# A change to a kernel

A Trainium2 kernel in raw Bass. Each change is traced through the code before it is run; then its result is given, and at the end why.

## The inputs

From the reference program:

~~~python
kernel_name = 'mk_gnn_resnorm_d2_gnn_r8_0943e0'
~~~

The reference program's inputs, by name, type and shape:

~~~text
x: float32 [12500, 64]
src: int32 [200000]
dst: int32 [200000]
edge_attr_32: float32 [200000, 32]
L0_gnn_u: float32 [1]
L0_gnn_W1f: float32 [96, 128]
L0_gnn_b1f: float32 [128]
L0_gnn_W2f: float32 [128, 64]
L0_gnn_b2f: float32 [64]
L0_gnn_W1p: float32 [96, 128]
L0_gnn_b1p: float32 [128]
L0_gnn_W2p: float32 [128, 64]
L0_gnn_b2p: float32 [64]
L0_gnn_Wc1: float32 [128, 128]
L0_gnn_bc1: float32 [128]
L0_gnn_Wc2: float32 [128, 64]
L0_gnn_bc2: float32 [64]
L1_gnn_Wl0: float32 [64, 64]
L1_gnn_bl0: float32 [64]
L1_gnn_Wr0: float32 [64, 64]
L1_gnn_Wl1: float32 [64, 64]
L1_gnn_bl1: float32 [64]
L1_gnn_Wr1: float32 [64, 64]
~~~

## The kernel

This version passes the check below. Parts that the changes do not touch are left out, as marked.

~~~python
from contextlib import ExitStack
import concourse.bass as bass
from concourse import mybir
F32 = mybir.dt.float32
I32 = mybir.dt.int32
ALU = mybir.AluOpType
ACT = mybir.ActivationFunctionType
AX_X = mybir.AxisListType.X
P = 128
N = 12500
E = 200000
D = 64
DE = 32
H = 128
TILES = 4
GROUP = TILES * P
GROUPS = -(-E // GROUP)
LAST = E - GROUP
OVERLAP = (GROUPS - 1) * GROUP - LAST
PAIRS = (GROUPS - 1) // 2
W = 64
NW = N + W
CH = 500
CP, CQ = 125, 4
CHUNKS = N // CH
ROWS = 12800
ZCOLS = ROWS * D // P
LOADS = [98, 98, 98, GROUPS - 3 * 98]
EPS_LN = 1e-5
EPS_NORM = 1e-12
SLOPE = 0.01
def build(nc, x, src, dst, ea, W1f, b1f, W2f, b2f, W1p, b1p, W2p, b2p, Wc1, bc1, Wc2, bc2,
          Wl0, bl0, Wr0, Wl1, bl1, Wr1, out):
    Ap = nc.dram_tensor("Ap", [N, H], F32).ap()
    Af = nc.dram_tensor("Af", [NW, H], F32).ap()
    future = [nc.dram_tensor(f"future{q}", [ROWS, D], F32).ap() for q in range(TILES)]
    x1T = nc.dram_tensor("x1T", [CHUNKS, D, CH], F32).ap()
    h1T = nc.dram_tensor("h1T", [CHUNKS, D, CH], F32).ap()
    x1 = nc.dram_tensor("x1", [N, D], F32).ap()
    h1 = nc.dram_tensor("h1", [N, D], F32).ap()
    ctx = ExitStack()
    with ctx:
        def sb(name, shape, dt=F32):
            return ctx.enter_context(nc.sbuf_tensor(name, shape, dt))
        stage = [ExitStack()]
        def tmp(name, shape, dt=F32):
            return stage[0].enter_context(nc.sbuf_tensor(name, shape, dt))
# ... lines 48 to 50 left out
        def ps(name, shape):
            return ctx.enter_context(nc.psum_tensor(name, shape, F32))
        def sem(name):
            return ctx.enter_context(nc.semaphore(name))
# ... lines 55 to 61 left out
        mean = sb("mean", [D, D])
        window = sb("window", [P, W])
        window_i = sb("window_i", [P, W], I32)
        dump = sb("dump", [P, 1])
        dump_i = sb("dump_i", [P, 1], I32)
# ... lines 67 to 81 left out
        blcol = sb("blcol", [D, 2])
        src_i = sb("src_i", [P, GROUPS, TILES], I32)
        rel0 = sb("rel0", [P, GROUPS, TILES])
        rel = sb("rel", [P, GROUPS, TILES])
        base0 = sb("base0", [1, GROUPS])
        base = sb("base", [1, GROUPS])
        base_i = sb("base_i", [1, GROUPS], I32)
        gidx = sb("gidx", [P, 2, TILES], I32)
        rounds_i = sb("rounds_i", [1, 1], I32)
        s_const = sem("s_const")
        s_weights = sem("s_weights")
        s_iota = sem("s_iota")
        def weight_loads(sp):
            loads = [
# ... lines 96 to 121 left out
        span = acc[0:98, 5 * big + 8:5 * big + 12]
        spans = cnt[0:1, 0:GROUPS]
        widest = cnt[0:1, 1000:1001]
        widest_i = cnt[0:1, 1001:1002].bitcast(I32)
        more_i = cnt[0:1, 1002:1003].bitcast(I32)
        lastrows = LOADS[3]
        parts = [(0, 98, 0, 3), (0, lastrows, 3, 4)]
        s_idx = sem("s_idx")
        s_float = sem("s_float")
        s_ext = sem("s_ext")
        s_rel = sem("s_rel")
        s_turn = sem("s_turn")
        s_turned = sem("s_turned")
        s_rowt = sem("s_rowt")
        s_row = sem("s_row")
        with nc.Block() as block:
            @block.sync
            def _(sp):
                n = 0
                for name, a, to in (("dst", dst, dst_g), ("src", src, src_g)):
                    g0 = 0
                    for c, size in enumerate(LOADS):
                        full = size - (c == 3)
                        sp.dma_start(to[0:full, c, :], a[g0 * GROUP:(g0 + full) * GROUP].rearrange(
                            "(g e) -> g e", e=GROUP)).then_inc(s_idx, 16)
                        g0 += size
                        n += 16
                    sp.dma_start(to[lastrows - 1:lastrows, 3, :],
                                 a[LAST:E].rearrange("(g e) -> g e", e=GROUP)).then_inc(s_idx, 16)
                    n += 16
                w = weight_loads(sp)
                sp.wait_ge(s_weights, w)
            @block.gpsimd
            def _(pool):
                nc.gpsimd.memset(ident[:, :], 0.0).then_inc(s_iota, 1)
                nc.gpsimd.memset(ident2[:, :], 0.0).then_inc(s_iota, 1)
                nc.gpsimd.memset(triu[:, :], 1.0).then_inc(s_iota, 1)
                nc.gpsimd.memset(ones[:, :], 1.0).then_inc(s_const, 1)
                nc.gpsimd.memset(mean[:, :], 1.0 / D).then_inc(s_const, 1)
                nc.gpsimd.memset(eps[:, :], EPS_LN).then_inc(s_const, 1)
                nc.gpsimd.iota(window_i[:, :], pattern=[[1, W]], base=0, channel_multiplier=0).then_inc(s_iota, 1)
                nc.gpsimd.iota(dump_i[:, :], pattern=[[0, 1]], base=N, channel_multiplier=1).then_inc(s_iota, 1)
                pool.wait_ge(s_iota, 5)
                nc.gpsimd.affine_select(out=ident[:, :], in_=ident[:, :], compare_op=ALU.not_equal, fill=1.0,
                                        base=0, pattern=[[-1, P]], channel_multiplier=1).then_inc(s_const, 1)
                nc.gpsimd.affine_select(out=ident2[:, :], in_=ident2[:, :], compare_op=ALU.not_equal, fill=2.0,
                                        base=0, pattern=[[-1, P]], channel_multiplier=1).then_inc(s_const, 1)
                nc.gpsimd.affine_select(out=triu[:, :], in_=triu[:, :], compare_op=ALU.is_ge, fill=0.0,
                                        base=0, pattern=[[1, P]], channel_multiplier=-1).then_inc(s_const, 1)
                nc.gpsimd.tensor_copy(window[:, :], window_i[:, :]).then_inc(s_const, 1)
                nc.gpsimd.tensor_copy(dump[:, :], dump_i[:, :]).then_inc(s_const, 1)
            @block.vector
            def _(dve):
                dve.wait_ge(s_idx, 16 * 10)
                for p0, p1, c0, c1 in parts:
                    dve.tensor_copy(dst_f[p0:p1, c0:c1, :], dst_g[p0:p1, c0:c1, :]).then_inc(s_float, 1)
                    dve.tensor_copy(src_f[p0:p1, c0:c1, :], src_g[p0:p1, c0:c1, :]).then_inc(s_float, 1)
                dve.wait_ge(s_float, 4)
                for p0, p1, c0, c1 in parts:
                    dve.tensor_reduce(low[p0:p1, c0:c1], dst_f[p0:p1, c0:c1, :], AX_X, ALU.min).then_inc(s_ext, 1)
                    dve.tensor_reduce(high[p0:p1, c0:c1], dst_f[p0:p1, c0:c1, :], AX_X, ALU.max).then_inc(s_ext, 1)
                dve.wait_ge(s_ext, 4)
                for c in range(4):
                    dve.tensor_scalar(rel_f[0:LOADS[c], c, :], dst_f[0:LOADS[c], c, :], low[0:LOADS[c], c:c + 1],
                                      None, ALU.subtract).then_inc(s_rel, 1)
                for p0, p1, c0, c1 in parts:
                    dve.tensor_tensor(span[p0:p1, c0:c1], high[p0:p1, c0:c1], low[p0:p1, c0:c1],
                                      ALU.subtract).then_inc(s_rel, 1)
                k = 0
                g0 = 0
                for c, size in enumerate(LOADS):
                    for to in (rel0, src_i):
                        dve.wait_ge(s_turn, k + 1)
                        t = bank[k % 2][:, 0:TILES * size].rearrange("p (q g) -> p q g", q=TILES)
                        dve.tensor_copy(to[:, g0:g0 + size, :].rearrange("p g q -> p q g"), t).then_inc(s_turned, 1)
                        k += 1
                    g0 += size
                dve.wait_ge(s_turned, 8)
                dve.memset(rel0[0:OVERLAP // TILES, GROUPS - 1, :], -1.0e6)
                dve.wait_ge(s_rowt, 1)
                dve.tensor_copy(base0[:, :], bank[2][0:1, 0:GROUPS])
                dve.tensor_copy(spans, bank[3][0:1, 0:GROUPS]).then_inc(s_row, 1)
                dve.wait_ge(s_row, 1)
                dve.tensor_reduce(widest, spans, AX_X, ALU.max).then_inc(s_row, 1)
                dve.wait_ge(s_row, 2)
                dve.tensor_copy(widest_i, widest).then_inc(s_row, 1)
                dve.wait_ge(s_row, 3)
                dve.tensor_single_scalar(more_i, widest_i, W.bit_length() - 1, ALU.logical_shift_right).then_inc(s_row, 1)
                dve.wait_ge(s_row, 4)
                dve.tensor_scalar(rounds_i[:, :], more_i, 1, None, ALU.add).then_inc(s_row, 1)
            @block.tensor
            def _(pe):
                pe.wait_ge(s_const, 8)
                pe.wait_ge(s_rel, 6)
                k = 0
                for c, size in enumerate(LOADS):
                    for frm in (rel_f, src_f):
                        if k >= 2:
                            pe.wait_ge(s_turned, k - 1)
                        for q in range(TILES):
                            v = frm[0:size, c, :].rearrange("g (p q) -> g q p", q=TILES)
                            last = pe.transpose(bank[k % 2][:, q * size:(q + 1) * size], v[:, q, :],
                                                ident[0:size, 0:size])
                        last.then_inc(s_turn, 1)
                        k += 1
                g0 = 0
                for c, size in enumerate(LOADS):
                    pe.transpose(bank[2][0:1, g0:g0 + size], low[0:size, c:c + 1], ident[0:size, 0:size])
                    last = pe.transpose(bank[3][0:1, g0:g0 + size], span[0:size, c:c + 1], ident[0:size, 0:size])
                    g0 += size
                last.then_inc(s_rowt, 1)
        xin = sb("xin", [CP, 2, CQ * D])
        chunkT = tmp("chunkT", [D, 2, CH])
        table = tmp("table", [CP, 2, CQ, 2 * H])
        x_c = x.rearrange("(c p q) d -> c p (q d)", p=CP, q=CQ)
        Ap_c = Ap.rearrange("(c p q) h -> c p q h", p=CP, q=CQ)
        Af_c = Af[0:N, :].rearrange("(c p q) h -> c p q h", p=CP, q=CQ)
        sA_x = [sem(f"sA_x{b}") for b in range(2)]
        sA_store = [sem(f"sA_store{b}") for b in range(2)]
        sA_zero = sem("sA_zero")
        sA_zeroed = sem("sA_zeroed")
        sA_t = sem("sA_t")
        sA_T = sem("sA_T")
        sA_h = sem("sA_h")
        sA_tab = sem("sA_tab")
        with nc.Block() as block:
            @block.sync
            def _(sp):
                for c in range(CHUNKS):
                    b = c % 2
                    if c >= 2:
                        sp.wait_ge(sA_t, c - 1)
                    sp.dma_start(xin[:, b, :], x_c[c]).then_inc(sA_x[b], 16)
            @block.scalar
            def _(act):
                for c in range(CHUNKS):
                    act.wait_ge(sA_t, c + 1)
                    if c >= 2:
                        act.wait_ge(sA_h, c - 1)
                    act.copy(chunkT[:, c % 2, :], bank[c % 2][0:D, 0:CH]).then_inc(sA_T, 1)
            @block.tensor
            def _(pe):
                for l in range(2):
                    pe.transpose(bank[6][:, l * D:(l + 1) * D], wlr[:, l, :], ident[0:D, 0:D])
                for c in range(CHUNKS + 1):
                    if c < CHUNKS:
                        b = c % 2
                        pe.wait_ge(sA_x[b], 16 * (c // 2 + 1))
                        if c >= 2:
                            pe.wait_ge(sA_T, c - 1)
                        for q in range(CQ):
                            last = pe.transpose(bank[b][0:D, q * CP:(q + 1) * CP],
                                                xin[:, b, q * D:(q + 1) * D], ident[0:CP, 0:CP])
                        last.then_inc(sA_t, 1)
                    if c >= 1:
                        k = c - 1
                        b = k % 2
                        pe.wait_ge(sA_T, k + 1)
                        if k >= 2:
                            pe.wait_ge(sA_tab, 2 * (k - 1))
                        for q in range(CQ):
                            last = pe.matmul(bank[2 + 2 * b + q // 2][0:CP, (q % 2) * 256:(q % 2) * 256 + 256],
                                             chunkT[:, b, q * CP:(q + 1) * CP], w1x[:, :], start=True, stop=True)
                        last.then_inc(sA_h, 1)
            @block.vector
            def _(dve):
                dve.memset(acc[:, :], 0.0).then_inc(sA_zero, 1)
                dve.memset(cnt[:, :], 0.0)
                dve.tensor_copy(rel[:, :, :], rel0[:, :, :])
                dve.tensor_copy(base[:, :], base0[:, :])
                dve.wait_ge(sA_h, 1)
                dve.tensor_copy(wlrT[:, :, :], bank[6][:, 0:2 * D].rearrange("p (l d) -> p l d", l=2))
                for c in range(CHUNKS):
                    b = c % 2
                    dve.wait_ge(sA_h, c + 1)
                    if c >= 2:
                        dve.wait_ge(sA_store[b], 32 * (c // 2))
                    for h in range(2):
                        dve.tensor_tensor(
                            table[:, b, 2 * h:2 * h + 2, :],
                            bank[2 + 2 * b + h][0:CP, :].rearrange("p (q n) -> p q n", q=2),
                            b1row[0:CP, :].unsqueeze(1).to_broadcast([CP, 2, 2 * H]), ALU.add).then_inc(sA_tab, 1)
            @block.gpsimd
            def _(pool):
                pool.wait_ge(sA_zero, 1)
                for q in range(TILES):
                    pool.dma_start(future[q].rearrange("(p r) d -> p (r d)", p=P), acc[:, 0:ZCOLS]).then_inc(sA_zeroed, 16)
                pool.dma_start(Af[N:NW, :], acc[0:W, 0:H]).then_inc(sA_zeroed, 16)
                for c in range(CHUNKS):
                    b = c % 2
                    pool.wait_ge(sA_tab, 2 * (c + 1))
                    pool.dma_start(Ap_c[c], table[:, b, :, 0:H]).then_inc(sA_store[b], 16)
                    pool.dma_start(Af_c[c], table[:, b, :, H:2 * H]).then_inc(sA_store[b], 16)
                pool.wait_ge(sA_zeroed, 16 * (TILES + 1))
                pool.wait_ge(sA_store[0], 32 * ((CHUNKS + 1) // 2))
                pool.wait_ge(sA_store[1], 32 * (CHUNKS // 2))
        next_stage()
        rounds = nc.values_load(rounds_i[0:1, 0:1], min_val=1, max_val=N // W + 1)
        srcm = tmp("srcm", [P, GROUPS, TILES])
        inwin = tmp("inwin", [P, GROUPS, TILES])
        comb = tmp("comb", [P, 2, TILES, DE + W])
        wwin = tmp("wwin", [DE + W, 2, H])
        gbuf = tmp("gbuf", [P, 2, TILES, H])
        skey = tmp("skey", [P, 2, TILES])
        equal = tmp("equal", [P, 2, TILES, P])
        later = tmp("later", [P, 2, TILES])
        away = tmp("away", [P, 2, TILES])
        pick = tmp("pick", [P, 2, TILES])
        sidx = tmp("sidx", [P, 2, TILES], I32)
        featT = tmp("featT", [DE + W, 2, GROUP])
        hidf = tmp("hidf", [H, 2, GROUP])
        msg = tmp("msg", [P, 2, TILES, D])
        sbuf = tmp("sbuf", [P, 2, TILES, D])
        pre = tmp("pre", [P, 2, GROUP])
        hidp = tmp("hidp", [P, 2, GROUP])
        psR, psT, psF, psP, psM, psD, psS = bank[0:7]
        edge_sems = {}
        def esem(name):
            edge_sems[name] = sem(name)
            return edge_sems[name]
        s_prep = esem("s_prep")
        s_wedge = esem("s_wedge")
        s_ea = [esem(f"s_ea{b}") for b in range(2)]
        s_win = [esem(f"s_win{b}") for b in range(2)]
        s_gat = [esem(f"s_gat{b}") for b in range(2)]
        s_sc = [esem(f"s_sc{q}") for q in range(TILES)]
        s_open = esem("s_open")
        s_scdone = esem("s_scdone")
        s_gidx = esem("s_gidx")
        s_sm = esem("s_sm")
        s_oh = esem("s_oh")
        s_eu = esem("s_eu")
        s_away = esem("s_away")
        s_pick = esem("s_pick")
        s_sidx = esem("s_sidx")
        s_msb = esem("s_msb")
        s_pre = esem("s_pre")
        s_acc = esem("s_acc")
        s_stk = esem("s_stk")
        s_slope = esem("s_slope")
        s_hf = esem("s_hf")
        s_hp = esem("s_hp")
        s_sb = esem("s_sb")
        s_R = esem("s_R")
        s_T = esem("s_T")
        s_F = esem("s_F")
        s_P = esem("s_P")
        s_M = esem("s_M")
        s_D = esem("s_D")
        s_S = esem("s_S")
        def over_groups(eng, step, first=0):
            step(0, 0, 0, True)
            step(1, 0, 1, True)
            with eng.Fori(1, PAIRS) as i:
                step(2 * i, i, 0, False)
                step(2 * i + 1, i, 1, False)
            step(GROUPS - 1, PAIRS, 0, False)
        def final(g):
            return isinstance(g, int) and g == GROUPS - 1
        def windows(dve, done):
            dve.tensor_scalar(base_i[:, :], base[:, :], float(N), None, ALU.min).then_inc(done, 1)
        def next_windows(dve):
            dve.tensor_scalar(rel[:, :, :], rel[:, :, :], -float(W), None, ALU.add)
            dve.tensor_scalar(base[:, :], base[:, :], float(W), None, ALU.add)
        ea_main = ea[0:(GROUPS - 1) * GROUP, :].rearrange("(g p q) f -> g p q f", p=P, q=TILES)
        ea_last = ea[LAST:E, :].rearrange("(p q) f -> p q f", q=TILES)
        window_b = window[:, :].unsqueeze(1).to_broadcast([P, TILES, W])
        with nc.Fori(0, rounds):
            with nc.Block() as block:
                @block.sync
                def _(sp):
                    for b in range(2):
                        sp.dma_start(wwin[0:DE, b, :], W1f[D:D + DE, :]).then_inc(s_wedge, 16)
                    sp.wait_ge(s_prep, 4)
                    def step(g, pair, b, early):
                        if not early:
                            sp.wait_ge(s_T, g - 1)
                        sp.dma_start(comb[:, b, :, 0:DE], ea_last if final(g) else ea_main[g]).then_inc(s_ea[b], 16)
                        row = sp.value_load(base_i[0:1, g:g + 1] if isinstance(g, int)
                                            else base_i[0:1, bass.DynSlice(g, 1)], min_val=0, max_val=N)
                        if not early:
                            sp.wait_ge(s_F, g - 1)
                        sp.dma_start(wwin[DE:DE + W, b, :], Af[bass.DynSlice(row, W), :]).then_inc(s_win[b], 16)
                    over_groups(sp, step)
                @block.gpsimd
                def _(pool):
                    def gathers(b):
                        for q in range(TILES):
                            pool.indirect_dma_start(
                                out=gbuf[:, b, q, :], out_offset=None, in_=Ap[:, :],
                                in_offset=bass.IndirectOffsetOnAxis(ap=gidx[:, b, q:q + 1], axis=0)).then_inc(s_gat[b], 16)
                    pool.wait_ge(s_gidx, 1)
                    gathers(0)
                    def step(g, pair, b, early):
                        if not final(g):
                            if not (isinstance(g, int) and g == 0):
                                pool.wait_ge(s_pre, g)
                            pool.wait_ge(s_gidx, g + 2)
                            pool.sem_inc(s_open, 1)
                            gathers(1 - b)
                        if not (isinstance(g, int) and g == 0):
                            for q in range(TILES):
                                pool.wait_ge(s_sc[q], 16 * g)
                        pool.wait_ge(s_sidx, g + 1)
                        pool.wait_ge(s_sb, g + 1)
                        pool.sem_inc(s_scdone, 1)
                        for q in range(TILES):
                            pool.indirect_dma_start(
                                out=future[q][:, :],
                                out_offset=bass.IndirectOffsetOnAxis(ap=sidx[:, b, q:q + 1], axis=0),
                                in_=sbuf[:, b, q, :], in_offset=None, compute_op=ALU.add).then_inc(s_sc[q], 16)
                    over_groups(pool, step)
                    for q in range(TILES):
                        pool.wait_ge(s_sc[q], 16 * GROUPS)
                @block.vector
                def _(dve):
                    windows(dve, s_prep)
                    dve.tensor_single_scalar(inwin[:, :, :], rel[:, :, :], 0.0, ALU.is_ge).then_inc(s_prep, 1)
                    dve.tensor_scalar(srcm[:, :, :], src_i[:, :, :], dump[:, 0:1], None, ALU.subtract).then_inc(s_prep, 1)
                    dve.wait_ge(s_prep, 3)
                    dve.scalar_tensor_tensor(out=inwin[:, :, :], in0=rel[:, :, :], scalar=float(W), in1=inwin[:, :, :],
                                             op0=ALU.is_lt, op1=ALU.mult).then_inc(s_prep, 1)
                    dve.wait_ge(s_prep, 4)
                    dve.tensor_tensor(srcm[:, :, :], srcm[:, :, :], inwin[:, :, :], ALU.mult).then_inc(s_prep, 1)
                    dve.wait_ge(s_prep, 5)
                    dve.tensor_scalar(srcm[:, :, :], srcm[:, :, :], dump[:, 0:1], None, ALU.add).then_inc(s_prep, 1)
                    dve.tensor_copy(gidx[:, 0, :], src_i[:, 0, :]).then_inc(s_gidx, 1)
                    dve.wait_ge(s_prep, 6)
                    def col(t, g):
                        return t[:, g, :] if isinstance(g, int) else t[:, bass.DynSlice(g, 1), :].rearrange("p a q -> p (a q)")
                    def add_sums(g):
                        at = dve.value_load(base_i[0:1, g:g + 1] if isinstance(g, int)
                                            else base_i[0:1, bass.DynSlice(g, 1)], min_val=0, max_val=N)
                        if not (isinstance(g, int) and g == 0):
                            dve.wait_ge(s_acc, 2 * g)
                        dve.wait_ge(s_S, g + 1)
                        v = acc[:, bass.DynSlice(at, W)]
                        dve.tensor_tensor(v, v, psS[:, 0:W], ALU.add).then_inc(s_acc, 1)
                        v = cnt[:, bass.DynSlice(at, W)]
                        dve.tensor_tensor(v, v, psS[0:D, W:2 * W], ALU.add).then_inc(s_acc, 1)
                    def step(g, pair, b, early):
                        if not final(g):
                            dve.tensor_copy(gidx[:, 1 - b, :], col(src_i, g + 1)).then_inc(s_gidx, 1)
                        if not early:
                            dve.wait_ge(s_R, g - 1)
                        dve.tensor_copy(skey[:, b, :], col(srcm, g)).then_inc(s_sm, 1)
                        if not early:
                            dve.wait_ge(s_S, g - 1)
                        dve.tensor_tensor(comb[:, b, :, DE:DE + W], window_b,
                                          col(rel, g).unsqueeze(2).to_broadcast([P, TILES, W]),
                                          ALU.is_equal).then_inc(s_oh, 1)
                        dve.wait_ge(s_sm, g + 1)
                        dve.tensor_scalar(away[:, b, :], skey[:, b, :], dump[:, 0:1], None, ALU.subtract).then_inc(s_away, 1)
                        if not early:
                            dve.wait_ge(s_D, g - 1)
                        dve.wait_ge(s_R, g + 1)
                        for q in range(TILES):
                            dve.scalar_tensor_tensor(out=equal[:, b, q, :], in0=psR[:, q * P:(q + 1) * P],
                                                     scalar=skey[:, b, q:q + 1], in1=triu[:, :],
                                                     op0=ALU.is_equal, op1=ALU.mult,
                                                     accum_out=later[:, b, q:q + 1]).then_inc(s_eu, 1)
                        if not (isinstance(g, int) and g == 0):
                            add_sums(g - 1)
                        dve.wait_ge(s_away, g + 1)
                        dve.wait_ge(s_eu, 4 * g + 4)
                        dve.scalar_tensor_tensor(out=pick[:, b, :], in0=later[:, b, :], scalar=1.0, in1=away[:, b, :],
                                                 op0=ALU.is_equal, op1=ALU.mult).then_inc(s_pick, 1)
                        if not early:
                            dve.wait_ge(s_scdone, g)
                        dve.wait_ge(s_pick, g + 1)
                        dve.tensor_scalar(sidx[:, b, :], pick[:, b, :], dump[:, 0:1], None, ALU.add).then_inc(s_sidx, 1)
                        dve.wait_ge(s_slope, g + 1)
                        dve.tensor_tensor(hidf[:, b, :], hidf[:, b, :], psF[:, :], ALU.max).then_inc(s_hf, 1)
                        dve.wait_ge(s_gat[b], 64 * pair + 64)
                        dve.wait_ge(s_P, g + 1)
                        dve.tensor_tensor(pre[:, b, :], psP[:, :], gbuf[:, b, :, :].rearrange("p q h -> p (q h)"),
                                          ALU.add).then_inc(s_pre, 1)
                        dve.wait_ge(s_M, g + 1)
                        dve.tensor_tensor(msg[:, b, :, :], psM[:, 0:TILES * D].rearrange("p (q d) -> p q d", q=TILES),
                                          b2frow[:, :].unsqueeze(1).to_broadcast([P, TILES, D]),
                                          ALU.add).then_inc(s_msb, 1)
                        dve.wait_ge(s_pre, g + 1)
                        dve.scalar_tensor_tensor(out=hidp[:, b, :], in0=pre[:, b, :], scalar=SLOPE, in1=pre[:, b, :],
                                                 op0=ALU.mult, op1=ALU.max).then_inc(s_hp, 1)
                    over_groups(dve, step)
                    add_sums(GROUPS - 1)
                    next_windows(dve)
                @block.scalar
                def _(act):
                    def step(g, pair, b, early):
                        if not early:
                            act.wait_ge(s_P, g - 1)
                        act.wait_ge(s_T, g + 1)
                        act.copy(featT[:, b, :], psT[0:DE + W, :]).then_inc(s_stk, 1)
                        if not early:
                            act.wait_ge(s_M, g - 1)
                        act.wait_ge(s_F, g + 1)
                        act.activation(hidf[:, b, :], psF[:, :], ACT.Copy, scale=SLOPE).then_inc(s_slope, 1)
                        if not early:
                            act.wait_ge(s_scdone, g)
                        act.wait_ge(s_D, g + 1)
                        act.copy(sbuf[:, b, :, :], psD[:, 0:TILES * D].rearrange("p (q d) -> p q d", q=TILES)).then_inc(s_sb, 1)
                    over_groups(act, step)
                @block.tensor
                def _(pe):
# ... lines 527 to 537 left out
                    pe.wait_ge(s_wedge, 32)
                    def step(g, pair, b, early):
                        first = isinstance(g, int) and g == 0
                        if not first:
# ... lines 542 to 546 left out
                        last.then_inc(s_R, 1)
                        pe.wait_ge(s_ea[b], 16 * pair + 16)
                        if not first:
                            pe.wait_ge(s_stk, g)
# ... lines 551 to 554 left out
                        if not first:
                            sums(g - 1, 1 - b)
                        pe.wait_ge(s_win[b], 16 * pair + 16)
                        if not first:
                            pe.wait_ge(s_hf, g)
# ... lines 560 to 582 left out
                    over_groups(pe, step)
                    sums(GROUPS - 1, 0)
            for s in edge_sems.values():
                nc.sync.sem_clear(s)
# ... lines 587 to 601 left out
        out_c = out.rearrange("(c p q) d -> c p (q d)", p=CP, q=CQ)
        sC_in = [sem(f"sC_in{b}") for b in range(2)]
        sC_st = [sem(f"sC_st{b}") for b in range(2)]
        (sC_v, sC_v2, sC_fs, sC_flow, sC_yc, sC_x1, sC_fT, sC_hc, sC_y, sC_sq, sC_sd, sC_row,
         sC_P, sC_F, sC_H, sC_O, sC_m, sC_s, sC_N, sC_act) = [sem(f"sC_{i}") for i in range(20)]
        with nc.Block() as block:
            @block.sync
            def _(sp):
                for c in range(CHUNKS + 1):
                    if c < CHUNKS:
                        b = c % 2
                        if c >= 2:
                            sp.wait_ge(sC_O, c - 1)
                            sp.wait_ge(sC_fs, c - 1)
                        sp.dma_start(xin[:, b, :], x_c[c]).then_inc(sC_in[b], 16)
                        for k in range(TILES):
                            sp.dma_start(fut[:, b, k, :], future_c[k][c]).then_inc(sC_in[b], 16)
                    if c >= 1:
                        k = c - 1
                        sp.wait_ge(sC_x1, k + 1)
                        sp.dma_start(x1T[k], y_b[:, k % 2, :]).then_inc(sC_st[k % 2], 16)
                        sp.wait_ge(sC_row, k + 1)
                        sp.dma_start(x1_c[k], rows[:, k % 2, :]).then_inc(sC_st[k % 2], 16)
                sp.wait_ge(sC_st[0], 32 * ((CHUNKS + 1) // 2))
                sp.wait_ge(sC_st[1], 32 * (CHUNKS // 2))
            @block.vector
            def _(dve):
# ... lines 629 to 633 left out
                for c in range(CHUNKS):
                    b = c % 2
                    dve.wait_ge(sC_in[b], 80 * (c // 2 + 1))
                    if c >= 2:
                        dve.wait_ge(sC_F, c - 1)
                    link(dve.tensor_tensor(fsum[:, b, :], fut[:, b, 0, :], fut[:, b, 1, :], ALU.add))
                    link(dve.tensor_tensor(fsum[:, b, :], fsum[:, b, :], fut[:, b, 2, :], ALU.add))
                    dve.tensor_tensor(fsum[:, b, :], fsum[:, b, :], fut[:, b, 3, :], ALU.add).then_inc(sC_fs, 1)
                    dve.wait_ge(sC_P, c + 1)
                    link(dve.scalar_tensor_tensor(out=cols(past_b[:, b, :]), in0=by_slot(cnt, c), scalar=b2pcol[:, 0:1],
                                                  in1=cols(bank[0][0:D, 0:CH]), op0=ALU.mult, op1=ALU.add))
                    n = cnt[:, c * CH:(c + 1) * CH]
                    link(dve.tensor_scalar(n, n, 1.0, None, ALU.max))
                    link(dve.reciprocal(n, n))
                    if c >= 2:
# ... lines 649 to 660 left out
                dve.memset(acc[0:D, :], 0.0)
                dve.tensor_copy(rel[:, :, :], rel0[:, :, :])
                dve.tensor_copy(base[:, :], base0[:, :])
            @block.scalar
            def _(act):
                for c in range(CHUNKS):
                    b = c % 2
                    act.wait_ge(sC_F, c + 1)
                    if c >= 2:
                        act.wait_ge(sC_H, c - 1)
                    act.copy(futT_b[:, b, :], bank[1][0:D, 0:CH]).then_inc(sC_fT, 1)
                    act.wait_ge(sC_H, c + 1)
                    if c >= 2:
                        act.wait_ge(sC_O, c - 1)
                    act.activation(hidc[:, b, :], bank[2][:, 0:CH], ACT.Identity, bias=bc1col[:, 0:1]).then_inc(sC_hc, 1)
                    act.wait_ge(sC_O, c + 1)
                    if c >= 2:
                        act.wait_ge(sC_st[b], 32 * (c // 2))
                        act.wait_ge(sC_N, c - 1)
                    act.activation(y_b[:, b, :], bank[3][0:D, 0:CH], ACT.Identity, bias=bc2col[:, 0:1]).then_inc(sC_y, 1)
                    act.wait_ge(sC_yc, c + 1)
                    if c >= 2:
                        act.wait_ge(sC_x1, c - 1)
                    act.activation(sq_b[:, b, :], yc_b[:, b, :], ACT.Square).then_inc(sC_sq, 1)
                    act.wait_ge(sC_s, c + 1)
                    act.activation(sq_b[:, b, :], bank[5][0:D, 0:CH], ACT.Sqrt, bias=eps[0:D, 0:1]).then_inc(sC_sd, 1)
                    act.wait_ge(sC_N, c + 1)
                    act.copy(rows[:, b, :], bank[6][0:CP, 0:CQ * D]).then_inc(sC_row, 1)
# ... lines 689 to 713 left out
                    pe.matmul(bank[3][0:D, 0:CH], wc2[:, :], hidc[:, b, :], start=True, stop=False, skip_group_check=True)
                    for q in range(CQ):
                        last = pe.matmul(bank[3][0:D, q * CP:(q + 1) * CP], xin[:, b, q * D:(q + 1) * D],
                                         ident2[0:CP, 0:CP], start=False, stop=(q == CQ - 1), skip_group_check=True)
                    last.then_inc(sC_O, 1)
                    pe.wait_ge(sC_y, c + 1)
                    pe.matmul(bank[4][0:D, 0:CH], mean[:, :], y_b[:, b, :], start=True, stop=True).then_inc(sC_m, 1)
                    pe.wait_ge(sC_sq, c + 1)
                    pe.matmul(bank[5][0:D, 0:CH], mean[:, :], sq_b[:, b, :], start=True, stop=True).then_inc(sC_s, 1)
                    pe.wait_ge(sC_x1, c + 1)
                    for q in range(CQ):
                        last = pe.transpose(bank[6][0:CP, q * D:(q + 1) * D], y_b[:, b, q * CP:(q + 1) * CP],
                                            ident[0:D, 0:D])
                    last.then_inc(sC_N, 1)
        kst = sb("kst", [2 * D, 2, CH])
        oneh = sb("oneh", [P, 2, TILES, W])
        gb1 = sb("gb1", [P, 2, TILES, D])
        h_b, hs_b, n_b, ho_b, x1c_b, yy_b = nT
        for layer in range(2):
            frm = (x1, h1)[layer]
            frmT = (x1T, h1T)[layer]
            L = f"L{layer}_"
            layer_sems = []
            def lsem(name):
                layer_sems.append(sem(L + name))
                return layer_sems[-1]
            t_prep = lsem("prep")
            t_gat = [lsem(f"gat{b}") for b in range(2)]
            t_gidx = lsem("gidx")
            t_open = lsem("open")
            t_oh = lsem("oh")
            t_S = lsem("S")
            t_acc = lsem("acc")
            with nc.Fori(0, rounds):
                with nc.Block() as block:
                    @block.gpsimd
                    def _(pool):
                        def step(g, pair, b, early):
                            pool.wait_ge(t_gidx, g + 1)
                            if not early:
                                pool.wait_ge(t_S, g - 1)
                            pool.sem_inc(t_open, 1)
                            for q in range(TILES):
                                pool.indirect_dma_start(
                                    out=gb1[:, b, q, :], out_offset=None, in_=frm[:, :],
                                    in_offset=bass.IndirectOffsetOnAxis(ap=gidx[:, b, q:q + 1], axis=0)).then_inc(t_gat[b], 16)
                        over_groups(pool, step)
                    @block.vector
                    def _(dve):
                        windows(dve, t_prep)
                        dve.wait_ge(t_prep, 1)
                        def col(t, g):
                            return t[:, g, :] if isinstance(g, int) else t[:, bass.DynSlice(g, 1), :].rearrange("p a q -> p (a q)")
                        def add_sums(g, b):
                            at = dve.value_load(base_i[0:1, g:g + 1] if isinstance(g, int)
                                                else base_i[0:1, bass.DynSlice(g, 1)], min_val=0, max_val=N)
                            if not (isinstance(g, int) and g == 0):
                                dve.wait_ge(t_acc, g)
                            dve.wait_ge(t_S, g + 1)
                            v = acc[0:D, bass.DynSlice(at, W)]
                            dve.tensor_tensor(v, v, bank[b][0:D, 0:W], ALU.add).then_inc(t_acc, 1)
                        def step(g, pair, b, early):
                            if not early:
                                dve.wait_ge(t_S, g - 1)
                            dve.tensor_copy(gidx[:, b, :], col(src_i, g)).then_inc(t_gidx, 1)
                            dve.tensor_tensor(oneh[:, b, :, :], window_b,
                                              col(rel, g).unsqueeze(2).to_broadcast([P, TILES, W]),
                                              ALU.is_equal).then_inc(t_oh, 1)
                            if not (isinstance(g, int) and g == 0):
                                add_sums(g - 1, 1 - b)
                        over_groups(dve, step)
                        add_sums(GROUPS - 1, 0)
                        next_windows(dve)
                    @block.tensor
                    def _(pe):
                        def step(g, pair, b, early):
                            if not early:
                                pe.wait_ge(t_acc, g - 1)
                            pe.wait_ge(t_oh, g + 1)
                            pe.wait_ge(t_gat[b], 64 * pair + 64)
                            pe.sem_inc(t_open, 1)
                            for q in range(TILES):
                                last = pe.matmul(bank[b][0:D, 0:W], gb1[:, b, q, :], oneh[:, b, q, :],
                                                 start=(q == 0), stop=(q == TILES - 1))
                            last.then_inc(t_S, 1)
                        over_groups(pe, step)
                for s in layer_sems:
                    nc.sync.sem_clear(s)
                nc.all_engine_barrier()
            u_in = [sem(f"{L}in{b}") for b in range(2)]
            u_st = [sem(f"{L}st{b}") for b in range(2)]
            (u_v, u_k, u_h, u_sq, u_n, u_ho, u_row, u_H, u_V, u_N, u_y, u_yc, u_sy, u_sd, u_m, u_s) = \
                [sem(f"{L}{i}") for i in range(16)]
            loads = 1 if layer == 0 else 2
            stores = 2 if layer == 0 else 1
            with nc.Block() as block:
                @block.sync
                def _(sp):
                    for c in range(CHUNKS + 1):
                        if c < CHUNKS:
                            b = c % 2
                            if c >= 2:
                                sp.wait_ge(u_H, c - 1)
                                if layer == 1:
                                    sp.wait_ge(u_y, c - 1)
                            sp.dma_start(kst[D:2 * D, b, :], frmT[c]).then_inc(u_in[b], 16)
                            if layer == 1:
                                sp.dma_start(x1c_b[:, b, :], x1T[c]).then_inc(u_in[b], 16)
                        if c >= 1:
                            k = c - 1
                            if layer == 0:
                                sp.wait_ge(u_ho, k + 1)
                                sp.dma_start(h1T[k], ho_b[:, k % 2, :]).then_inc(u_st[k % 2], 16)
                            sp.wait_ge(u_row, k + 1)
                            sp.dma_start((h1_c, out_c)[layer][k], rows[:, k % 2, :]).then_inc(u_st[k % 2], 16)
                    sp.wait_ge(u_st[0], 16 * stores * ((CHUNKS + 1) // 2))
                    sp.wait_ge(u_st[1], 16 * stores * (CHUNKS // 2))
                @block.vector
                def _(dve):
                    v = [0]
                    def link(ins):
                        v[0] += 1
                        ins.then_inc(u_v, 1)
                        dve.wait_ge(u_v, v[0])
                    for c in range(CHUNKS):
                        b = c % 2
                        if c >= 2:
                            dve.wait_ge(u_H, c - 1)
                        dve.tensor_tensor(cols(kst[0:D, b, :]), by_slot(acc[0:D, :], c), by_slot(cnt, c), ALU.mult).then_inc(u_k, 1)
                        dve.wait_ge(u_n, c + 1)
                        link(dve.tensor_scalar(n_b[:, b, :], n_b[:, b, :], EPS_NORM, None, ALU.max))
                        link(dve.reciprocal(n_b[:, b, :], n_b[:, b, :]))
                        dve.wait_ge(u_h, c + 1)
                        if c >= 2 and layer == 0:
                            dve.wait_ge(u_N, c - 1)
                            dve.wait_ge(u_st[b], 16 * stores * (c // 2))
                        dve.scalar_tensor_tensor(out=ho_b[:, b, :], in0=h_b[:, b, :], scalar=0.0, in1=n_b[:, b, :],
                                                 op0=ALU.max, op1=ALU.mult).then_inc(u_ho, 1)
                        if layer == 1:
                            dve.wait_ge(u_ho, c + 1)
                            dve.wait_ge(u_in[b], 32 * (c // 2 + 1))
                            if c >= 2:
                                dve.wait_ge(u_N, c - 1)
                            dve.tensor_tensor(yy_b[:, b, :], ho_b[:, b, :], x1c_b[:, b, :], ALU.add).then_inc(u_y, 1)
                            dve.wait_ge(u_m, 2 * c + 1)
                            dve.tensor_tensor(ho_b[:, b, :], yy_b[:, b, :], bank[3][0:D, 0:CH], ALU.subtract).then_inc(u_yc, 1)
                            dve.wait_ge(u_sd, c + 1)
                            link(dve.reciprocal(hs_b[:, b, :], hs_b[:, b, :]))
                            dve.tensor_tensor(yy_b[:, b, :], ho_b[:, b, :], hs_b[:, b, :], ALU.mult).then_inc(u_sy, 1)
                    if layer == 0:
                        dve.memset(acc[0:D, :], 0.0)
                        dve.tensor_copy(rel[:, :, :], rel0[:, :, :])
                        dve.tensor_copy(base[:, :], base0[:, :])
                @block.scalar
                def _(act):
                    for c in range(CHUNKS):
                        b = c % 2
                        act.wait_ge(u_H, c + 1)
                        if c >= 2:
                            act.wait_ge(u_ho, c - 1)
                        act.activation(h_b[:, b, :], bank[0][0:D, 0:CH], ACT.Identity, bias=blcol[:, layer:layer + 1]).then_inc(u_h, 1)
                        act.wait_ge(u_h, c + 1)
                        if c >= 2:
                            act.wait_ge(u_V, c - 1)
                            if layer == 1:
                                act.wait_ge(u_sy, c - 1)
                        act.activation(hs_b[:, b, :], h_b[:, b, :], ACT.Square).then_inc(u_sq, 1)
                        act.wait_ge(u_V, c + 1)
                        act.activation(n_b[:, b, :], bank[1][0:D, 0:CH], ACT.Sqrt).then_inc(u_n, 1)
                        if layer == 1:
                            act.wait_ge(u_yc, c + 1)
                            act.activation(hs_b[:, b, :], ho_b[:, b, :], ACT.Square).then_inc(u_s, 1)
                            act.wait_ge(u_m, 2 * c + 2)
                            act.activation(hs_b[:, b, :], bank[4][0:D, 0:CH], ACT.Sqrt, bias=eps[0:D, 0:1]).then_inc(u_sd, 1)
                        act.wait_ge(u_N, c + 1)
                        if c >= 2:
                            act.wait_ge(u_st[b], 16 * stores * (c // 2))
                        act.copy(rows[:, b, :], bank[2][0:CP, 0:CQ * D]).then_inc(u_row, 1)
                @block.tensor
                def _(pe):
                    for c in range(CHUNKS):
                        b = c % 2
                        pe.wait_ge(u_in[b], 16 * loads * (c // 2 + 1))
                        pe.wait_ge(u_k, c + 1)
                        if c >= 1:
                            pe.wait_ge(u_h, c)
                        pe.matmul(bank[0][0:D, 0:CH], wlrT[:, layer, :], kst[:, b, :], start=True, stop=True).then_inc(u_H, 1)
                        pe.wait_ge(u_sq, c + 1)
                        pe.matmul(bank[1][0:D, 0:CH], ones[0:D, :], hs_b[:, b, :], start=True, stop=True).then_inc(u_V, 1)
                        if layer == 0:
                            pe.wait_ge(u_ho, c + 1)
                            final_b = ho_b
                        else:
                            pe.wait_ge(u_y, c + 1)
                            pe.matmul(bank[3][0:D, 0:CH], mean[:, :], yy_b[:, b, :], start=True, stop=True).then_inc(u_m, 1)
                            pe.wait_ge(u_s, c + 1)
                            pe.matmul(bank[4][0:D, 0:CH], mean[:, :], hs_b[:, b, :], start=True, stop=True).then_inc(u_m, 1)
                            pe.wait_ge(u_sy, c + 1)
                            final_b = yy_b
                        if c >= 1:
                            pe.wait_ge(u_row, c)
                        for q in range(CQ):
                            last = pe.transpose(bank[2][0:CP, q * D:(q + 1) * D], final_b[:, b, q * CP:(q + 1) * CP],
                                                ident[0:D, 0:D])
                        last.then_inc(u_N, 1)
_INS = ['x', 'src', 'dst', 'edge_attr_32', 'L0_gnn_W1f', 'L0_gnn_b1f', 'L0_gnn_W2f', 'L0_gnn_b2f',
        'L0_gnn_W1p', 'L0_gnn_b1p', 'L0_gnn_W2p', 'L0_gnn_b2p', 'L0_gnn_Wc1', 'L0_gnn_bc1', 'L0_gnn_Wc2', 'L0_gnn_bc2',
        'L1_gnn_Wl0', 'L1_gnn_bl0', 'L1_gnn_Wr0', 'L1_gnn_Wl1', 'L1_gnn_bl1', 'L1_gnn_Wr1']
_OUTS = [((N, D), 'float32')]
def kernel(**inputs):
    import numpy as _np
    import concourse.bacc as _bacc
    from concourse import mybir as _mybir
    from concourse.bass_utils import run_bass_kernel_spmd as _run
    nc = _bacc.Bacc("TRN2", target_bir_lowering=False, num_devices=1)
    arrays, args = {}, []
    for name in _INS:
        a = _np.ascontiguousarray(inputs[name])
        arrays[f"in_{name}_dram"] = a
        args.append(nc.dram_tensor(f"in_{name}_dram", a.shape, _mybir.dt.from_np(a.dtype), kind="ExternalInput").ap())
    for i, (shape, dtype) in enumerate(_OUTS):
        dt = _mybir.dt.from_np(_np.dtype(dtype))
        args.append(nc.dram_tensor(f"out_{i}_dram", shape, dt, kind="ExternalOutput").ap())
# ... lines 937 to 940 left out
~~~

## The check

Each version is built for the chip and then run in the instruction-level simulator with its race detector on. The run must end, and the outputs must be finite and agree with the reference within bounds. A version can fail by a data race, a semaphore race, a deadlock, NaN or inf, wrong values, a read of memory that it has not written, or a refusal by the build. The simulator fills memory that was never written with NaN and refuses most reads of bytes that still belong to an earlier tile.

## Change 1, to the kernel above

~~~diff
--- before.py
+++ after.py
@@ -154,6 +154,7 @@
             @block.gpsimd
             def _(pool):
                 nc.gpsimd.memset(ident[:, :], 0.0).then_inc(s_iota, 1)
+                nc.gpsimd.memset(window[:, 32:64], -5.0).then_inc(s_iota, 1)
                 nc.gpsimd.memset(ident2[:, :], 0.0).then_inc(s_iota, 1)
                 nc.gpsimd.memset(triu[:, :], 1.0).then_inc(s_iota, 1)
                 nc.gpsimd.memset(ones[:, :], 1.0).then_inc(s_const, 1)
@@ -161,14 +162,14 @@
                 nc.gpsimd.memset(eps[:, :], EPS_LN).then_inc(s_const, 1)
                 nc.gpsimd.iota(window_i[:, :], pattern=[[1, W]], base=0, channel_multiplier=0).then_inc(s_iota, 1)
                 nc.gpsimd.iota(dump_i[:, :], pattern=[[0, 1]], base=N, channel_multiplier=1).then_inc(s_iota, 1)
-                pool.wait_ge(s_iota, 5)
+                pool.wait_ge(s_iota, 6)
                 nc.gpsimd.affine_select(out=ident[:, :], in_=ident[:, :], compare_op=ALU.not_equal, fill=1.0,
                                         base=0, pattern=[[-1, P]], channel_multiplier=1).then_inc(s_const, 1)
                 nc.gpsimd.affine_select(out=ident2[:, :], in_=ident2[:, :], compare_op=ALU.not_equal, fill=2.0,
                                         base=0, pattern=[[-1, P]], channel_multiplier=1).then_inc(s_const, 1)
                 nc.gpsimd.affine_select(out=triu[:, :], in_=triu[:, :], compare_op=ALU.is_ge, fill=0.0,
                                         base=0, pattern=[[1, P]], channel_multiplier=-1).then_inc(s_const, 1)
-                nc.gpsimd.tensor_copy(window[:, :], window_i[:, :]).then_inc(s_const, 1)
+                nc.gpsimd.tensor_copy(window[:, 0:32], window_i[:, 0:32]).then_inc(s_const, 1)
                 nc.gpsimd.tensor_copy(dump[:, :], dump_i[:, :]).then_inc(s_const, 1)
             @block.vector
             def _(dve):
@@ -206,7 +207,7 @@
                 dve.wait_ge(s_row, 2)
                 dve.tensor_copy(widest_i, widest).then_inc(s_row, 1)
                 dve.wait_ge(s_row, 3)
-                dve.tensor_single_scalar(more_i, widest_i, W.bit_length() - 1, ALU.logical_shift_right).then_inc(s_row, 1)
+                dve.tensor_single_scalar(more_i, widest_i, 5, ALU.logical_shift_right).then_inc(s_row, 1)
                 dve.wait_ge(s_row, 4)
                 dve.tensor_scalar(rounds_i[:, :], more_i, 1, None, ALU.add).then_inc(s_row, 1)
             @block.tensor
@@ -316,7 +317,7 @@
                 pool.wait_ge(sA_store[0], 32 * ((CHUNKS + 1) // 2))
                 pool.wait_ge(sA_store[1], 32 * (CHUNKS // 2))
         next_stage()
-        rounds = nc.values_load(rounds_i[0:1, 0:1], min_val=1, max_val=N // W + 1)
+        rounds = nc.values_load(rounds_i[0:1, 0:1], min_val=1, max_val=N // 32 + 1)
         srcm = tmp("srcm", [P, GROUPS, TILES])
         inwin = tmp("inwin", [P, GROUPS, TILES])
         comb = tmp("comb", [P, 2, TILES, DE + W])
@@ -381,8 +382,8 @@
         def windows(dve, done):
             dve.tensor_scalar(base_i[:, :], base[:, :], float(N), None, ALU.min).then_inc(done, 1)
         def next_windows(dve):
-            dve.tensor_scalar(rel[:, :, :], rel[:, :, :], -float(W), None, ALU.add)
-            dve.tensor_scalar(base[:, :], base[:, :], float(W), None, ALU.add)
+            dve.tensor_scalar(rel[:, :, :], rel[:, :, :], -32.0, None, ALU.add)
+            dve.tensor_scalar(base[:, :], base[:, :], 32.0, None, ALU.add)
         ea_main = ea[0:(GROUPS - 1) * GROUP, :].rearrange("(g p q) f -> g p q f", p=P, q=TILES)
         ea_last = ea[LAST:E, :].rearrange("(p q) f -> p q f", q=TILES)
         window_b = window[:, :].unsqueeze(1).to_broadcast([P, TILES, W])
@@ -439,7 +440,7 @@
                     dve.tensor_single_scalar(inwin[:, :, :], rel[:, :, :], 0.0, ALU.is_ge).then_inc(s_prep, 1)
                     dve.tensor_scalar(srcm[:, :, :], src_i[:, :, :], dump[:, 0:1], None, ALU.subtract).then_inc(s_prep, 1)
                     dve.wait_ge(s_prep, 3)
-                    dve.scalar_tensor_tensor(out=inwin[:, :, :], in0=rel[:, :, :], scalar=float(W), in1=inwin[:, :, :],
+                    dve.scalar_tensor_tensor(out=inwin[:, :, :], in0=rel[:, :, :], scalar=32.0, in1=inwin[:, :, :],
                                              op0=ALU.is_lt, op1=ALU.mult).then_inc(s_prep, 1)
                     dve.wait_ge(s_prep, 4)
                     dve.tensor_tensor(srcm[:, :, :], srcm[:, :, :], inwin[:, :, :], ALU.mult).then_inc(s_prep, 1)
~~~

### Trace

1. The hunks, in order.
   - Hunk 1 adds `memset(window[:, 32:64], -5.0)` on gpsimd with an increment on `s_iota`.
   - Hunk 2 raises the wait to `s_iota` 6 and narrows the copy into `window` to columns 0:32.
   - Hunk 3 changes the shift that makes `more_i` from `W.bit_length() - 1` to 5.
   - Hunk 4 changes `max_val` of `rounds` to `N // 32 + 1`.
   - Hunk 5 makes `next_windows` step `rel` and `base` by 32.
   - Hunk 6 makes the upper bound of `inwin` 32.0.
   - W, NW, the PSUM columns, the `Af` rows and the `acc` slices stay at 64.

2. The `s_iota` count. The incrementing instructions are the memsets of `ident`, `window[:, 32:64]`, `ident2` and `triu`, then the iotas for `window_i` and `dump_i`. That is 4 + 2 = 6, equal to `pool.wait_ge(s_iota, 6)`. Before the change it was 3 + 2 = 5. All six are issued before the wait on the same queue, so it is met only when all six have completed.

3. The `s_const` count. The increments are `ones`, `mean`, `eps`, three selects and two copies, making 8, with `pe.wait_ge(s_const, 8)` unchanged. The narrowed copy still carries its increment.

4. Who writes each byte of `window`? Columns 0:32 come from the copy, after the wait that covers `window_i`. Columns 32:64 come from the memset. The two ranges are disjoint, so there is no write-write overlap. The first reader is the DVE in the edge stage, several blocks later. The copy's neighbour, `tensor_copy(dump)`, touches another tensor. `window` is `sb`, not `tmp`, so it is not released by `next_stage`. The memset value is fp32 into an fp32 SBUF tensor, legal on GpSimd.

5. Can -5.0 match a `rel` value? `rel` is an integer: dst minus the group's low, less 32 per round. Once an edge's window has passed, `rel` is negative. Round r has `rel = d - 32r`. With d = 27 and r = 1, `rel` is -5. Then `is_equal(window, rel)` is true at all 32 columns 32..63, and the one-hot row is 32 ones, adding that edge's contribution to 32 wrong nodes. So the question is whether round 1 is ever run, and whether an edge with d mod 32 = 27 exists.

6. The number of rounds. `spans` is `high - low` per group of 512 consecutive edges; `widest` is its maximum. `rounds = (widest >> 5) + 1`. With E = 200000 over N = 12500 the mean degree is 16, so if dst is sorted, a group of 512 spans near 32 nodes: the passing kernel's windowing on `low` presumes locality. Across 391 groups, the widest span exceeds 31 for ordinary random degrees; the mean is 512/16 = 32 and some group must reach beyond it. If dst were unsorted, spans would be thousands and rounds hundreds. Is a span of at most 31 for every group possible? The groups' spans plus the boundary steps must cover the range of dst: the sum of (high - low) over groups, with gaps between neighbours, covers about 12499. With 391 groups, 12499/391 is about 31.97. For sorted dst, a gap between neighbouring groups is 0 or 1 or slightly more, so a maximum of 31 would need almost every group to be at 31 with gaps of 1. Random degrees do not do that, so rounds is at least 2.

7. Does an edge with `rel` = -5 then occur in round 1? It needs d = 27 in some group: node low + 27 receiving an edge in that group. With a typical span near 32 and about 16 edges per node, nearly every group has such edges. So in round 1 hundreds of groups have about 16 edges each at `rel` = -5.

8. Does anything mask these edges? `inwin` is `(rel >= 0) * (rel < 32)`, and it only multiplies `srcm`, which drives `skey` and the future scatter. The one-hot in `comb[:, b, :, DE:DE + W]` is computed from `col(rel, g)` straight, without `inwin`. The same holds for `oneh` in the later layers: `window_b` against `rel`, no mask. So the mask does not close the suspicion.

9. Where do the wrong ones go? `add_sums` adds `psS[:, 0:W]` into `acc[:, at:at+64]` and `psS[0:D, W:2*W]` into `cnt`. The `sums` helper's lines are left out, but the consumers are printed: 64 columns are added per group. In the layer stage the printed matmul is complete: `gb1[:, b, q, :]` against `oneh[:, b, q, :]`, into `bank[b][0:D, 0:W]`, then added to `acc[0:D, at:at+64]`. With `at = low + 32` in round 1, columns 32..63 are nodes low + 64 to low + 95. Each gains the gathered rows of all edges with d = 27 of that group: about 16 rows added to a sum of about 16 rows. The mean over neighbours becomes mixed, and successive groups can overlap on these nodes.

10. Does a clamp hide it? `base_i` is `min(base, N)`, so only the last groups fall into the pad columns near N to N + 64. Middle groups, such as g = 200 with low near 6400, land on nodes near 6464 to 6495, well inside N.

11. What of the padding value? OVERLAP edges in the last group have `rel0` = -1.0e6; lowering by 32 per round keeps them at -1000032 and so on, never -5 within a few rounds.

12. Other places, briefly. Rows loaded from `Af` at `row` up to N + 63 stay inside NW = 12564. `acc` slices keep W = 64. Spacing by 32 with 32 live columns covers each d in exactly one round, so the correct sums are complete. In round 0, `rel` is at least 0, so -5 does not match; columns 32..63 are zero there. `max_val` 391 covers `(widest >> 5) + 1` for a span up to 12499: 390 + 1. No semaphore inside the loops changes count; clears per round are unchanged.

13. Are the wrong numbers finite? The added terms are finite features; `cnt` also only grows where the extra ones fall, and `max` with 1.0 remains. Nothing here produces NaN. The per-edge first MLP path also takes a wrong one-hot row, but edges outside the window have `srcm` equal to dump, so their scatter goes to dump rows.

14. Weighing. Counts, coverage and ordering of the new memset close. The fault met is the sentinel -5.0: it equals a reachable `rel` from round 1 on, unmasked in both one-hot builds. At least two rounds run with about 32 nodes per group, so the aggregation is corrupted over most nodes. The forecast is finite outputs that differ from the reference.

Verdict before the run: it gives wrong values (chance of passing: 4 in 100).

### Result

The version deadlocked.

~~~text
DeadlockException: Deadlock detected!
simulate(): machine quiescent with 21 timeline(s) still parked — deadlock:
  The program has branches, so an instruction said to be still to come may never run.
  Core 0: PL is stuck at I-1151 (DMACopy, kernel.py:430): it waits for descriptor-ring space: Sem128 is 320 and must be >= 12800.
  Core 0: PE is stuck at I-1721 (Matmult, kernel.py:573): s_hf (Sem147) is 11 and must be >= 12. DVE I-1215 (TensorTensor, kernel.py:495) adds 1 on each pass of its loop, and DVE is stuck in that loop at I-1403; 4 more instructions would add to it.
  Core 0: DVE is stuck at I-1403 (EventSemaphore, just before kernel.py:493): s_scdone (Sem134) is 10 and must be >= 11. PL I-1029 (EventSemaphore, just before kernel.py:430) adds 1 on each pass of its loop, and PL is stuck in that loop at I-1151; 4 more instructions would add to it.
  Core 0: SP is stuck at I-7085 (FusedRegOps, just before kernel.py:400): s_T (Sem151) is 12 and must be >= 13. PE I-1552 (Matmult, kernel.py:554) adds 1 on each pass of its loop, and PE is stuck in that loop at I-172
~~~

## Trying a fix

PL's line says Sem128 is 320 and must be >= 12800. Counting back from s_scdone (Sem134) in creation order, Sem128 is `s_gat[1]`. A round gives it 195 * 64 = 12480; 12480 + 320 = 12800. So five groups of round 1 have landed, but the ring's target still includes round 0, which `nc.sync.sem_clear(s)` wiped. A shift of 6 gave one round; the shift of 5 makes a second. DVE, PE and SP wait behind PL; the message is cut at SP. This repair keeps counts of Pool's DMAs running and offsets their waits by round: `s_gat`, `s_sc` and, by the same slip, `t_gat`. Undoing the shift would lose edges. Step 5's sentinel -5.0 is a second fault and becomes -0.5.

~~~diff
--- before.py
+++ after.py
@@ -155,5 +155,5 @@
             def _(pool):
                 nc.gpsimd.memset(ident[:, :], 0.0).then_inc(s_iota, 1)
-                nc.gpsimd.memset(window[:, 32:64], -5.0).then_inc(s_iota, 1)
+                nc.gpsimd.memset(window[:, 32:64], -0.5).then_inc(s_iota, 1)
                 nc.gpsimd.memset(ident2[:, :], 0.0).then_inc(s_iota, 1)
                 nc.gpsimd.memset(triu[:, :], 1.0).then_inc(s_iota, 1)
@@ -345,6 +345,6 @@
         s_ea = [esem(f"s_ea{b}") for b in range(2)]
         s_win = [esem(f"s_win{b}") for b in range(2)]
-        s_gat = [esem(f"s_gat{b}") for b in range(2)]
-        s_sc = [esem(f"s_sc{q}") for q in range(TILES)]
+        s_gat = [sem(f"s_gat{b}") for b in range(2)]
+        s_sc = [sem(f"s_sc{q}") for q in range(TILES)]
         s_open = esem("s_open")
         s_scdone = esem("s_scdone")
@@ -388,5 +388,5 @@
         ea_last = ea[LAST:E, :].rearrange("(p q) f -> p q f", q=TILES)
         window_b = window[:, :].unsqueeze(1).to_broadcast([P, TILES, W])
-        with nc.Fori(0, rounds):
+        with nc.Fori(0, rounds) as r:
             with nc.Block() as block:
                 @block.sync
@@ -423,5 +423,5 @@
                         if not (isinstance(g, int) and g == 0):
                             for q in range(TILES):
-                                pool.wait_ge(s_sc[q], 16 * g)
+                                pool.wait_ge(s_sc[q], 16 * (r * GROUPS + g))
                         pool.wait_ge(s_sidx, g + 1)
                         pool.wait_ge(s_sb, g + 1)
@@ -434,5 +434,5 @@
                     over_groups(pool, step)
                     for q in range(TILES):
-                        pool.wait_ge(s_sc[q], 16 * GROUPS)
+                        pool.wait_ge(s_sc[q], 16 * (r * GROUPS + GROUPS))
                 @block.vector
                 def _(dve):
@@ -494,5 +494,5 @@
                         dve.wait_ge(s_slope, g + 1)
                         dve.tensor_tensor(hidf[:, b, :], hidf[:, b, :], psF[:, :], ALU.max).then_inc(s_hf, 1)
-                        dve.wait_ge(s_gat[b], 64 * pair + 64)
+                        dve.wait_ge(s_gat[b], 64 * (r * (PAIRS + 1 - b) + pair + 1))
                         dve.wait_ge(s_P, g + 1)
                         dve.tensor_tensor(pre[:, b, :], psP[:, :], gbuf[:, b, :, :].rearrange("p q h -> p (q h)"),
@@ -740,5 +740,5 @@
                 return layer_sems[-1]
             t_prep = lsem("prep")
-            t_gat = [lsem(f"gat{b}") for b in range(2)]
+            t_gat = [sem(f"{L}gat{b}") for b in range(2)]
             t_gidx = lsem("gidx")
             t_open = lsem("open")
@@ -746,5 +746,5 @@
             t_S = lsem("S")
             t_acc = lsem("acc")
-            with nc.Fori(0, rounds):
+            with nc.Fori(0, rounds) as r:
                 with nc.Block() as block:
                     @block.gpsimd
@@ -792,5 +792,5 @@
                                 pe.wait_ge(t_acc, g - 1)
                             pe.wait_ge(t_oh, g + 1)
-                            pe.wait_ge(t_gat[b], 64 * pair + 64)
+                            pe.wait_ge(t_gat[b], 64 * (r * (PAIRS + 1 - b) + pair + 1))
                             pe.sem_inc(t_open, 1)
                             for q in range(TILES):
~~~

Without the clear, the fifth odd group of round 1 brings `s_gat[1]` to 12800, the count the ring asks for. Per round the buffers take 196 and 195 groups, which `PAIRS + 1 - b` gives, and each scatter semaphore takes `16 * GROUPS`. The sentinel -0.5 equals no integer `rel`. The risks are the outer loop's variable inside wait expressions on three engines, a left-out line that waits on these semaphores, and a fault that only a second round shows. Chance of passing: 66 in 100.

The patched version passed the check.

The pass bears out uncleared counts with waits offset by `r` as a cure: the ring's target can be reached, and all rounds stay (the patched version was not run on a chip). It adds no wait and gives up no part of the change but the sentinel's value; the counts grow with every round. The `t_gat` and -0.5 hunks were not tested alone. "A shift of 6 gave one round" is likely, not printed. The "five groups of round 1" are five odd groups, 1 to 9, since `s_gat[1]` counts only those.

## Why change 1 failed

It comes from the message's arithmetic. Before the change the rounds loop likely made one trip, so no gather or scatter came after a clear of its own semaphore.

The second fault's rule: a sentinel in `window` must equal no reachable `rel`.

Harm on a chip is unclear.

The trace in hindsight. Step 12 drew too much from a count that holds for each round: "No semaphore inside the loops changes count; clears per round are unchanged." The clear is unchanged, but step 6 had just derived at least two rounds. It was never asked how many rounds the passing kernel ran. By the same estimate, spans near 32 give `>> 6` equal to 0, hence likely one round. So DMAs issued after `sem_clear` on a cleared semaphore were a newly exercised path. The printed `esem(f"s_gat{b}")`, the `sem_clear` loop and `nc.Fori(0, rounds)` show it.

The trace's own finding, -5.0 equal to a reachable `rel` in round 1 and unmasked in both one-hot builds, holds by the code but was not run to an output: the hang came first. Step 14's forecast of finite, differing outputs was false, because the hang was missed. In the failing version the layer loops clear `t_gat` the same way and would be exposed too (not run).

To carry over. When a change makes a runtime loop take a second trip, recheck every semaphore cleared between trips, especially those that Pool-issued DMAs increment, against waits whose count does not follow a `sem_clear`, the descriptor-ring wait included.
